# A change to a kernel

A Trainium2 kernel in Tile for eight cores. Each change is traced through the code before it is run; then its result is given, and at the end why.

## The inputs

From the reference program:

~~~python
kernel_name = 'mk_seq_postln_d1_jaxref_r4_1a34f2'
~~~

The reference program's inputs, by name, type and shape, before any split over the cores:

~~~text
L0_attn_x: bfloat16 [4, 1024, 256]
L0_attn_Wq: bfloat16 [256, 256]
L0_attn_Wk: bfloat16 [256, 256]
L0_attn_Wv: bfloat16 [256, 256]
L0_attn_Wo: bfloat16 [256, 256]
L0_ffn_ln_w: bfloat16 [256]
L0_ffn_ln_b: bfloat16 [256]
L0_ffn_router_w: bfloat16 [256, 8]
L0_ffn_gate_w: bfloat16 [8, 256, 512]
L0_ffn_up_w: bfloat16 [8, 256, 512]
L0_ffn_down_w: bfloat16 [8, 512, 256]
L0_ffn_sh_gate: bfloat16 [256, 512]
L0_ffn_sh_up: bfloat16 [256, 512]
L0_ffn_sh_down: bfloat16 [512, 256]
~~~

## The kernel

This version passes the check below. Parts that the changes do not touch are left out, as marked.

~~~python
import numpy as np
import ml_dtypes
import concourse.bass as bass
import concourse.tile as tile
from concourse import mybir
DT = mybir.dt
F32, BF, F16, F32R, U32, I32 = DT.float32, DT.bfloat16, DT.float16, DT.float32r, DT.uint32, DT.int32
A = mybir.AluOpType
ACTF = mybir.ActivationFunctionType
AX = mybir.AxisListType
EPS = 1e-5
SWAP = [(i + 16) % 32 for i in range(32)]
def input_shard_spec():
    return {"L0_attn_x": (("core_a", "core_b"), None, None)}
def _tables():
    inv = (1.0 / np.float32(10000.0) ** (np.arange(0, 16, 2, dtype=np.float32) / np.float32(16))).astype(np.float32)
    ang = (np.arange(1024, dtype=np.float32)[:, None] * inv[None, :]).astype(np.float32)
    ang = np.repeat(ang, 2, axis=-1)
    cs = np.concatenate([np.cos(ang), np.sin(ang)], axis=1).astype(np.float32).T
    tabk = np.ascontiguousarray(np.tile(cs, (4, 1)))
    tabq = np.stack([tabk[:, 0::2], tabk[:, 1::2]])
    k = np.arange(128)[:, None]
    q = np.arange(64)[None, :]
    mask = np.stack([(k <= 2 * q + h).astype(np.float32) for h in range(2)])
# ... lines 25 to 33 left out
def kernel(tc, ins, outs):
# ... lines 35 to 47 left out
    cf = np.concatenate([
        eye,
        np.tile(np.arange(8), (128, 1)),
        np.tile(64 * np.arange(8) + 64, (128, 1)),
        p + 128 * np.arange(8)[None, :],
        np.tile(8 + np.arange(7), (128, 1)),
        np.tile(64 * (1 + np.arange(7)), (128, 8)),
# ... lines 55 to 57 left out
    d_iota = nc.inline_tensor(np.tile(np.arange(960), (128, 1)).astype(np.float16), name="d_iota")
    h = nc.sync.partition_id() % 2
    x = ins["L0_attn_x"][0]
    ET = mybir.EngineType
# ... lines 62 to 69 left out
    ):
        cnt_ = [0]
        def nm(s):
            cnt_[0] += 1
            return f"{s}_{cnt_[0]}"
        def SB(dt=F32):
            return psS.tile([128, 2, 512 if dt == F32 else 1024], dt, name=nm("S"), tag="S")
        def OB(dt=F32):
            return psO.tile([128, 512 if dt == F32 else 1024], dt, name=nm("O"), tag="O")
        def MB(dt=F32):
            return psM.tile([128, 512 if dt == F32 else 1024], dt, name=nm("M"), tag="M")
        nc.scalar.preload_act_table_set("exp_and_others")
        iota = wp.tile([128, 960], F16, name="iota")
        warm = iota[:, 0:512].bitcast(BF)
        nc.vector.memset(warm, 0.0)
        def heat(n, ps):
            for _ in range(n):
                nc.tensor.matmul(ps, lhsT=warm[:, 0:128], rhs=warm, start=True, stop=True, skip_group_check=True)
        wqk = wp.tile([128, 2, 2, 256], BF, name="wqk")
        ca = wp.tile([128, 384], BF, name="ca")
        ident, sel = ca[:, 0:128], ca[:, 128:384]
        xrow = wp.tile([128, 8, 256], BF, name="xrow")
        xown = wp.tile([128, 4, 1, 256], BF, name="xown")
        tabk = wp.tile([128, 1024], F32, name="tabk")
        tabq = wp.tile([128, 576], F32, name="tabq")
        mask = tabq[:, 256:320]
        wv = wp.tile([128, 2, 256], BF, name="wv")
        wo = wp.tile([128, 2, 256], BF, name="wo")
# ... lines 98 to 112 left out
        cft = wp.tile([128, cf.shape[1]], F32, name="cft")
# ... lines 114 to 117 left out
        cbt = wp.tile([128, 256], BF, name="cbt")
        nc.sync.dma_start(out=cbt[:], in_=d_cb[:, :])
        trius, ones = cbt[:, 0:128], cbt[:, 128:256]
        lnrow = wp.tile([1, 512], BF, name="lnrow")
        nc.sync.dma_start(out=lnrow[:, 0:256], in_=ins["L0_ffn_ln_w"].rearrange("(o d) -> o d", o=1))
        nc.sync.dma_start(out=lnrow[:, 256:512], in_=ins["L0_ffn_ln_b"].rearrange("(o d) -> o d", o=1))
        lnc = wp.tile([128, 2, 2], BF, name="lnc")
        nc.sync.dma_start(out=lnc[:, 0], in_=ins["L0_ffn_ln_w"].rearrange("(t p) -> p t", p=128))
        nc.sync.dma_start(out=lnc[:, 1], in_=ins["L0_ffn_ln_b"].rearrange("(t p) -> p t", p=128))
        wrb = wp.tile([128, 2, 8], BF, name="wrb")
        nc.sync.dma_start(out=wrb[:], in_=ins["L0_ffn_router_w"].rearrange("(t p) e -> p t e", p=128))
        shg = wp.tile([128, 2, 2, 512], BF, name="shg")
        nc.sync.dma_start(out=shg[:, 0], in_=ins["L0_ffn_sh_gate"].rearrange("(t p) i -> p t i", p=128))
        nc.sync.dma_start(out=shg[:, 1], in_=ins["L0_ffn_sh_up"].rearrange("(t p) i -> p t i", p=128))
        nc.sync.dma_start(out=iota[:], in_=d_iota[:, :])
        shd = wp.tile([128, 4, 256], BF, name="shd")
        nc.sync.dma_start(out=shd[:], in_=ins["L0_ffn_sh_down"].rearrange("(t p) d -> p t d", p=128))
        wex = wp.tile([128, 8, 3072], BF, name="wex")
# ... lines 136 to 139 left out
        wpad = wp.tile([128, 2, 2, 512], BF, name="wpad")
        wvT = wp.tile([128, 2, 256], BF, name="wvT")
        wopad = wp.tile([128, 2, 16, 32], BF, name="wopad")
        xT = wp.tile([128, 2, 1024], BF, name="xT")
        xoT = wp.tile([128, 2, 512], BF, name="xoT")
        k32 = wp.tile([128, 4, 512], F32, name="k32")
        k32r = wp.tile([128, 4, 1024], F32R, name="k32r")
        qf = wp.tile([128, 4, 256], F32, name="qf")
        qr = wp.tile([128, 4, 256], F32R, name="qr")
        v32 = wp.tile([128, 8, 16, 32], F32, name="v32")
        woT = wp.tile([128, 4, 256], F32, name="woT")
        woTr = wp.tile([128, 4, 256], F32R, name="woTr")
        lnwb = wp.tile([128, 512], F32, name="lnwb")
        lncf = wp.tile([128, 2, 2], F32, name="lncf")
        wr = wp.tile([128, 2, 8], F32, name="wr")
        attnT = wp.tile([128, 4, 256], F32, name="attnT")
        attnR = wp.tile([128, 4, 256], F32R, name="attnR")
        Pb = wp.tile([128, 3, 4, 512], F32, name="Pb")
        chk = wp.tile([128, 8], F32, name="chk")
        x1 = wp.tile([128, 4, 256], F32, name="x1")
        xs = wp.tile([128, 4, 256], BF, name="xs")
        xfTb = wqk[:].rearrange("p a b c -> p (a b c)").rearrange("p (t f) -> p t f", t=2)
        lg = wp.tile([128, 4, 8], F32, name="lg")
        m8 = wp.tile([128, 4, 8], F32, name="m8")
        i8 = wp.tile([128, 4, 8], U32, name="i8")
        idx = wp.tile([128, 4], F32, name="idx")
        ohb = wp.tile([128, 4, 8], BF, name="ohb")
        score = wp.tile([128, 4], F32, name="score")
        nc.gpsimd.memset(v32[:, :, :, 16:20], 0.0)
        nc.gpsimd.memset(v32[:, :, :, 20:32], 1.0)
        for g in range(4):
            nc.gpsimd.memset(v32[:, :, 4 * g:4 * g + 4, 16 + g:17 + g], 1.0)
        nc.gpsimd.memset(wopad[:], 0.0)
        heat(6, psO.tile([128, 512], F32, name=nm("heat"), tag="O")[:])
        def wprep(t):
            ps = SB()
            for w in range(2):
                for dh in range(2):
                    nc.tensor.matmul(ps[:, w, 256 * dh:256 * dh + 256], lhsT=wqk[:, w, t, 128 * dh:128 * dh + 128], rhs=sel, start=(dh == 0), stop=True, skip_group_check=True)
            return ps
        def wprep_out(t, ps):
            nc.vector.tensor_copy(wpad[:, 0, :, 256 * t:256 * t + 256], ps[:, 0, :].rearrange("p (a b) -> p a b", a=2))
            nc.scalar.copy(wpad[:, 1, :, 256 * t:256 * t + 256], ps[:, 1, :].rearrange("p (a b) -> p a b", a=2))
        def transp(src_blocks, ps):
            n = len(src_blocks)
            pv = ps[:, 0:256 * n].rearrange("p (a b) -> p a b", a=2)
            for dh in range(2):
                for i, s in enumerate(src_blocks):
                    nc.tensor.transpose(pv[:, dh, 128 * i:128 * i + 128], s[:, 128 * dh:128 * dh + 128], ident)
            return pv
        def vproj(j, ps):
            pv = ps[:].rearrange("p (j c) -> p j c", j=2)
            for jj in range(2):
                for dh in range(2):
                    nc.tensor.matmul(pv[:, jj, :], lhsT=xT[:, dh, 128 * (j + jj):128 * (j + jj) + 128], rhs=wvT[:, dh, :], start=(jj == 0 and dh == 0), stop=(dh == 1), skip_group_check=True)
            nc.scalar.copy(v32[:, j:j + 2, :, 0:16], pv.rearrange("p j (h c) -> p j h c", h=16))
        def proj(ps, w, g, src):
            for dh in range(2):
                nc.tensor.matmul(ps, lhsT=wpad[:, w, dh, 128 * g:128 * g + 128], rhs=src[:, dh, :], start=(dh == 0), stop=(dh == 1))
        def ropeq(ps, g, tab, dst):
            qt = wk.tile([128, 256], F32, name=nm("qt"), tag="y")
            qs = wk.tile([128, 256], F32, name=nm("qs"), tag="z")
            nc.vector.tensor_tensor(out=qt[:], in0=ps, in1=tab, op=A.mult)
            nc.vector.stream_shuffle(out=qs[:], in_=qt[:], mask=SWAP)
            nc.gpsimd.tensor_tensor(out=dst, in0=qt[:], in1=qs[:], op=A.add)
# ... lines 205 to 212 left out
        def qk0(g, pq, pk):
            proj(pq, 0, g, xoT[:, :, 0:256])
            proj(pk, 1, g, xT[:, :, 0:512])
# ... lines 216 to 219 left out
        for dh in range(2):
            for t in range(2):
                nc.tensor.transpose(pvv[:, dh, 128 * t:128 * t + 128], wv[:, t, 128 * dh:128 * dh + 128], ident)
        qt0 = wk.tile([128, 256], F32, name=nm("qt"), tag="y")
        qs0 = wk.tile([128, 256], F32, name=nm("qs"), tag="z")
        nc.vector.tensor_tensor(out=qt0[:], in0=ps0[:, 0, 0:256], in1=tabq[:, 0:256], op=A.mult)
        nc.vector.tensor_tensor(out=k32[:, 0, 0:256], in0=ps0[:, 1, 0:256], in1=tabk[:, 0:256], op=A.mult)
        nc.vector.stream_shuffle(out=qs0[:], in_=qt0[:], mask=SWAP)
# ... lines 228 to 235 left out
        def st_pair(w, gs, src, tab, dst):
            S = {}
            def pe():
                S["ps"] = MB()
                for i, g in enumerate(gs):
                    proj2(S["ps"][:, 256 * i:256 * i + 256], w, g, src, i == 0)
            def post():
                for i, g in enumerate(gs):
                    ropeq(S["ps"][:, 256 * i:256 * i + 256], g, tab, dst[:, g, :])
            return (pe, post)
        def proj2(ps, w, g, src, first):
            for dh in range(2):
                nc.tensor.matmul(ps, lhsT=wpad[:, w, dh, 128 * g:128 * g + 128], rhs=src[:, dh, :], start=(first and dh == 0), stop=(dh == 1), skip_group_check=True)
        def st_k0(g, bank=MB):
            S = {}
            def pe():
                S["ps"] = bank()
                proj(S["ps"][:], 1, g, xT[:, :, 0:512])
            def post():
                nc.vector.tensor_tensor(out=k32[:, g, :], in0=S["ps"][:], in1=tabk[:, 0:512], op=A.mult)
            return (pe, post)
        def st_k(g):
            S = {}
            def pe():
                S["ps"] = MB()
                proj(S["ps"][:], 1, g, xT[:, :, 512:1024])
                nc.gpsimd.tensor_copy(k32r[:, g, 0:512], k32[:, g, :])
            def post():
                nc.vector.tensor_tensor(out=k32r[:, g, 512:1024], in0=S["ps"][:], in1=tabk[:, 512:1024], op=A.mult)
            return (pe, post)
        def st_v(j):
            S = {}
            def pe():
                S["ps"] = MB()
                pv = S["pv"] = S["ps"][:].rearrange("p (j c) -> p j c", j=2)
                for jj in range(2):
                    for dh in range(2):
                        nc.tensor.matmul(pv[:, jj, :], lhsT=xT[:, dh, 128 * (j + jj):128 * (j + jj) + 128], rhs=wvT[:, dh, :], start=(jj == 0 and dh == 0), stop=(dh == 1), skip_group_check=True)
            def post():
                nc.scalar.copy(v32[:, j:j + 2, :, 0:16], S["pv"].rearrange("p j (h c) -> p j h c", h=16))
            return (pe, post)
        def st_tr(dst, blocks, eng):
            S = {}
            def pe():
                S["pv"] = transp(blocks, MB(BF))
            def post():
                n = 64 * len(blocks)
                nc.scalar.copy(dst[:, :, 0:n], S["pv"][:, :, 0:n])
                nc.vector.tensor_copy(dst[:, :, n:2 * n], S["pv"][:, :, n:2 * n])
            return (pe, post)
        def st_wo():
            S = {}
            def pe():
                wf = wopad[:].rearrange("p t h c -> p t (h c)")
                ps = MB(BF)
                pv = S["pv"] = ps[:].rearrange("p (g c) -> p g c", g=4)
                for g in range(4):
                    for t in range(2):
                        nc.tensor.transpose(pv[:, g, 128 * t:128 * t + 128], wf[:, t, 128 * g:128 * g + 128], ident)
            def post():
                nc.vector.tensor_copy(woT[:], S["pv"])
                nc.gpsimd.tensor_copy(woTr[:], woT[:])
            return (pe, post)
        def st_ln():
            S = {}
            def pe():
                S["ps"] = MB()
                nc.tensor.matmul(S["ps"][:], lhsT=ones[0:1, :], rhs=lnrow[:], start=True, stop=True)
            def post():
                nc.scalar.copy(lnwb[:], S["ps"][:])
                nc.vector.tensor_copy(lncf[:], lnc[:])
                nc.vector.tensor_copy(wr[:], wrb[:])
            return (pe, post)
        def post_steps(T, early):
            S = {}
# ... lines 311 to 314 left out
            def wo_mm(gs):
                for g in gs:
                    nc.tensor.matmul(S["ps"][:, 0:256], lhsT=at[:, g, c:c + 128], rhs=wt[:, g, :], start=(g == 0), stop=(g == 3))
            def pe0():
                S["ps"] = bank()
                wo_mm([0, 1])
            def pe1():
                wo_mm([2, 3])
            def stats():
                S["y"] = wk.tile([128, 256], F32, name=nm("y"), tag="y")
                nc.vector.tensor_tensor(out=S["y"][:], in0=S["ps"][:, 0:256], in1=xown[:, T, 0, :], op=A.add)
                st = wk.tile([128, 6], F32, name=nm("st"), tag="st")
                S["mv"] = wk.tile([128, 2], F32, name=nm("mv"), tag="mv")
                nc.vector.bn_stats(out=st[:], in_=S["y"][:])
                nc.vector.bn_aggr(out=S["mv"][:], in_=st[:])
                vv = wk.tile([128, 2], F32, name=nm("vv"), tag="vv")
                nc.vector.tensor_scalar(vv[:, 0:1], S["mv"][:, 1:2], 1.0 + EPS, EPS * EPS, op0=A.mult, op1=A.add)
                nc.vector.tensor_scalar(vv[:, 1:2], S["mv"][:, 1:2], EPS, None, op0=A.add)
                S["rs"] = wk.tile([128, 2], F32, name=nm("rs"), tag="rs")
                nc.gpsimd.tensor_tensor(out=S["rs"][:], in0=vv[:], in1=mhalf[:, 0:2], op=A.pow)
            def zed():
                S["z"] = wk.tile([128, 256], F32, name=nm("z"), tag="z")
                nc.vector.tensor_scalar(S["z"][:], S["y"][:], S["mv"][:, 0:1], S["rs"][:, 0:1], op0=A.subtract, op1=A.mult)
            def x1f():
                nc.vector.tensor_scalar(x1[:, T, :], S["y"][:], S["mv"][:, 0:1], S["rs"][:, 1:2], op0=A.subtract, op1=A.mult)
            def xfrow():
                S["xf"] = wk.tile([128, 256], F32, name=nm("xf"), tag="xf")
                nc.gpsimd.tensor_tensor(out=S["xf"][:], in0=S["z"][:], in1=lnwb[:, 0:256], op=A.mult)
                nc.gpsimd.tensor_tensor(out=S["xf"][:], in0=S["xf"][:], in1=lnwb[:, 256:512], op=A.add)
            def pe_tr():
                S["pt"] = bank()
                for dh in range(2):
                    nc.tensor.transpose(S["pt"][:, 128 * dh:128 * dh + 128], S["z"][:, 128 * dh:128 * dh + 128], identf)
            def xft():
                S["xfT"] = wk.tile([128, 256], F32, name=nm("xfT"), tag="xfT")[:].rearrange("p (a b) -> p a b", a=2)
                for dh in range(2):
                    if early or dh == 1:
                        nc.vector.tensor_scalar(S["xfT"][:, dh, :], S["pt"][:, 128 * dh:128 * dh + 128], lncf[:, 0, dh:dh + 1], lncf[:, 1, dh:dh + 1], op0=A.mult, op1=A.add)
                    else:
                        nc.scalar.activation(S["xfT"][:, dh, :], S["pt"][:, 128 * dh:128 * dh + 128], ACTF.Identity, scale=lncf[:, 0, dh:dh + 1], bias=lncf[:, 1, dh:dh + 1])
            def xfb():
                (nc.gpsimd.tensor_copy if early else nc.scalar.copy)(xfTb[:, :, 128 * T:128 * T + 128], S["xfT"])
            def pe_lg():
                S["pl"] = bank()
                for dh in range(2):
                    nc.tensor.matmul(S["pl"][:, 0:8], lhsT=S["xfT"][:, dh, :], rhs=wr[:, dh, :], start=(dh == 0), stop=(dh == 1))
            def pick():
                nc.vector.tensor_copy(lg[:, T, :], S["pl"][:, 0:8])
                nc.vector.max(out=m8[:, T, :], in_=lg[:, T, :])
                nc.vector.max_index(out=i8[:, T, :], in_max=m8[:, T, :], in_values=lg[:, T, :])
                nc.vector.tensor_copy(idx[:, T:T + 1], i8[:, T, 0:1])
                nc.vector.tensor_scalar(ohb[:, T, :], iotae, idx[:, T:T + 1], None, op0=A.is_equal)
            def scoring():
                nc.scalar.activation(score[:, T:T + 1], m8[:, T, 0:1], ACTF.Tanh, scale=0.5)
                nc.gpsimd.tensor_scalar(score[:, T:T + 1], score[:, T:T + 1], 0.5, 0.5, op0=A.mult, op1=A.add)
                nc.gpsimd.tensor_scalar(xs[:, T, :], S["xf"][:], score[:, T:T + 1], None, op0=A.mult)
            return dict(pe0=pe0, pe1=pe1, stats=stats, zed=zed, x1=x1f, xfrow=xfrow, pe_tr=pe_tr, xft=xft, xfb=xfb, pe_lg=pe_lg, pick=pick, scoring=scoring)
        mid = xrow[:].rearrange("p j d -> p (j d)").rearrange("p (t f) -> p t f", t=4)
        def st_shared(it):
            S = {}
            def pe():
                ps = S["ps"] = MB()
                for gu in range(2):
                    for dh in range(2):
                        nc.tensor.matmul(ps[:, gu * 256:gu * 256 + 256], lhsT=shg[:, gu, dh, 128 * it:128 * it + 128], rhs=xfTb[:, dh, 0:256], start=(gu == 0 and dh == 0), stop=(dh == 1), skip_group_check=True)
            def post():
                ps = S["ps"]
                sg = wk.tile([128, 512], F32, name=nm("sg"), tag="sg")
                nc.scalar.activation(sg[:, 0:256], ps[:, 0:256], ACTF.Tanh, scale=0.5)
                nc.vector.scalar_tensor_tensor(sg[:, 0:256], sg[:, 0:256], 1.0, ps[:, 0:256], op0=A.add, op1=A.mult)
                nc.vector.scalar_tensor_tensor(mid[:, it, 0:256], sg[:, 0:256], 0.5, ps[:, 256:512], op0=A.mult, op1=A.mult)
            return (pe, post)
        def norm_early(T):
            sl = attnT[:, :, 128 * T:128 * T + 128]
            den = wk.tile([128, 256], F32, name=nm("dene"), tag="den")[:, 0:128]
            rec = wk.tile([128, 256], F32, name=nm("rece"), tag="rec")[:, 0:128]
            rb = wk.tile([128, 512], F32, name=nm("rb"), tag="sg")
            def a():
                nc.vector.tensor_reduce(out=den, in_=sl.rearrange("p g q -> p q g"), axis=AX.X, op=A.add)
                nc.vector.reciprocal(out=rec, in_=den)
            def b():
                for g in range(4):
                    nc.vector.stream_shuffle(out=rb[:, 128 * g:128 * g + 128], in_=rec, mask=[16 + g] * 32)
                nc.gpsimd.tensor_tensor(out=sl, in0=sl, in1=rb[:].rearrange("p (g q) -> p g q", g=4), op=A.mult)
                junk = wk.tile([128, 256], BF, name=nm("jke"), tag="jk", bufs=1)
                nc.vector.scalar_tensor_tensor(junk[:, 0:128], den, 1e-3, rec, op0=A.mult, op1=A.add, accum_out=chk[:, T:T + 1])
            return a, b
        def pieces(q0, q1, js):
            r = []
            for j in js:
                a = max(q0, 64 * j)
                r.append((j, a, q1 - a))
            return r
        plan = [(0, 128, [[0, 1]], 0), (128, 256, [[0, 1, 2, 3]], 1), (256, 512, [[4, 7], [5, 6], [0, 1], [2, 3]], 2)]
        units = []
# ... lines 410 to 413 left out
        def emit_qk(u):
            U = units[u]
            Sa, Sb = SB(), SB()
            U["S"] = (Sa, Sb)
            off = 0
            for i, (j, a, w) in enumerate(U["pcs"]):
                for hh in range(4):
                    r = slice(32 * hh, 32 * hh + 32)
                    if U["ti"] == 2:
                        l, rr = k32r[r, U["g"], 128 * j:128 * j + 128], qr[r, U["g"], a - 256:a - 256 + w]
                    else:
                        l, rr = k32[r, U["g"], 128 * j:128 * j + 128], qf[r, U["g"], a:a + w]
                    nc.tensor.matmul((Sa, Sb)[hh // 2][:, hh % 2, off:off + w], lhsT=l, rhs=rr, start=(i == 0), stop=True, skip_group_check=True)
                off += w
            U["w"] = off
        def emit_exp(u):
            U = units[u]
            P = U["P"] = Pb[:, u % 3]
            for i in range(2):
                nc.scalar.activation(P[:, 2 * i:2 * i + 2, 0:U["w"]], U["S"][i][:, :, 0:U["w"]], ACTF.Exp, scale=0.25)
        def emit_mask(u):
            U = units[u]
            P = U["P"]
            offs = []
            off = 0
            for (j, a, w) in U["pcs"]:
                if a == 64 * j:
                    offs.append(off)
                off += w
            if not offs:
                return
            st = offs[1] - offs[0]
            for i in range(2):
                if offs[0] + 2 * st <= 512:
                    v = P[:, 2 * i:2 * i + 2, offs[0]:offs[0] + 2 * st].rearrange("p h (k c) -> p h k c", k=2)[:, :, :, 0:64]
                else:
                    v = P[:, 2 * i:2 * i + 2, offs[0] - st + 64:offs[1] + 64].rearrange("p h (k c) -> p h k c", k=2)[:, :, :, st - 64:st]
                (nc.gpsimd if i == 0 else nc.vector).tensor_tensor(out=v, in0=v, in1=mask[:, None, None, :].to_broadcast([128, 2, 2, 64]), op=A.mult)
        Ocur = {}
        def emit_pv(u):
            U = units[u]
            if U["first"]:
                Ocur["O"] = OB()
            O = Ocur["O"]
            off = 0
            n = len(U["pcs"])
            for i, (j, a, w) in enumerate(U["pcs"]):
                for hh in range(4):
                    nc.tensor.matmul(O[32 * hh:32 * hh + 32, a - U["q0"]:a - U["q0"] + w], lhsT=v32[:, j, 4 * U["g"] + hh, :], rhs=U["P"][:, hh, off:off + w], start=(U["first"] and i == 0), stop=(U["last"] and i == n - 1), skip_group_check=True)
                off += w
            if not U["last"]:
                return None
            g = U["g"]
            def drain_early():
                nc.scalar.copy(attnT[:, g, U["q0"]:U["q1"]], O[:, 0:128])
            def drain():
                osb = wk.tile([128, 256], F32, name=nm("osb"), tag="osb", bufs=1)
                den = wk.tile([128, 256], F32, name=nm("den"), tag="den")
                rec = wk.tile([128, 256], F32, name=nm("rec"), tag="rec")
                nc.scalar.copy(osb[:], O[:, 0:256])
                nc.vector.stream_shuffle(out=den[:], in_=osb[:], mask=[16 + g] * 32)
                nc.vector.reciprocal(out=rec[:], in_=den[:])
                (nc.gpsimd if g < 3 else nc.vector).tensor_tensor(out=attnR[:, g, :], in0=osb[:], in1=rec[:], op=A.mult)
                junk = wk.tile([128, 256], BF, name=nm("jk"), tag="jk", bufs=1)
                nc.vector.scalar_tensor_tensor(junk[:], den[:], 1e-3, rec[:], op0=A.mult, op1=A.add, accum_out=chk[:, 2 + g:3 + g])
            return drain_early if U["ti"] < 2 else drain
        nc.gpsimd.tensor_copy(wopad[:, :, :, 0:16], wo[:].rearrange("p t (h c) -> p t h c", h=16))
        def seq(*fs):
            def f():
                for g in fs:
                    if g is not None:
                        g()
            return f
        n0, n1 = norm_early(0), norm_early(1)
        p0, p1 = post_steps(0, True), post_steps(1, True)
        steps = [
            st_v(0),
            st_k0(3),
            st_v(2),
            st_tr(xT[:, :, 512:1024], [xrow[:, j, :] for j in range(4, 8)], "m"),
            st_tr(xoT[:, :, 256:512], [xown[:, t, 0, :] for t in range(2, 4)], "m"),
# ... lines 495 to 505 left out
        sh = [st_shared(it) for it in range(4)]
        steps += [
            (k2[0], seq(k2[1], n0[1])),
            (q23[0], seq(q23[1], n1[0])),
# ... lines 510 to 519 left out
        steps += sh
        NU = len(units)
        emit_qk(0)
        pre = [st_pair(0, (2, 3), xoT[:, :, 0:256], tabq[:, 0:256], qf), st_k0(2, OB)]
        for f in pre:
            f[0]()
        later = [f[1] for f in pre]
        for u in range(NU):
            emit_exp(u)
# ... lines 529 to 531 left out
            emit_mask(u)
            if u + 1 < NU:
                emit_qk(u + 1)
            if steps:
# ... lines 536 to 544 left out
        d = emit_pv(NU - 1)
        for f in later:
            f()
        d()
        while steps:
            pe, post = steps.pop(0)
            pe()
            post and post()
        p2, p3 = post_steps(2, False), post_steps(3, False)
        p2["pe0"](), p2["pe1"](), p3["pe0"](), p3["pe1"]()
        p2["stats"](), p3["stats"](), p2["zed"]()
        p2["pe_tr"](), p2["xft"](), p3["zed"](), p3["pe_tr"](), p3["xft"]()
        p2["pe_lg"](), p3["pe_lg"](), p2["xfrow"](), p2["xfb"](), p3["xfrow"](), p3["xfb"]()
        p2["pick"](), p3["pick"](), p2["scoring"](), p3["scoring"]()
        p2["x1"](), p3["x1"]()
        shs = []
        for i2 in range(2):
            ps = SB()
            shs.append(ps)
            for i in range(2):
                it = 2 * i2 + i
                for gu in range(2):
                    for dh in range(2):
                        nc.tensor.matmul(ps[:, i, 256 * gu:256 * gu + 256], lhsT=shg[:, gu, dh, 128 * it:128 * it + 128], rhs=xfTb[:, dh, 256:512], start=(gu == 0 and dh == 0), stop=(dh == 1), skip_group_check=True)
        sgs = []
        for i2 in range(2):
            sg = wk.tile([128, 512], F32, name=nm("sgb"), tag="sg")
            sgs.append(sg)
            nc.scalar.activation(sg[:].rearrange("p (a b) -> p a b", a=2), shs[i2][:, :, 0:256], ACTF.Tanh, scale=0.5)
        ps = MB()
        for T in range(4):
            for t in range(T + 1):
                nc.tensor.matmul(ps[:, 8 * T:8 * T + 8], lhsT=(trius if t == T else ones), rhs=ohb[:, t, :], start=(T == 0 and t == 0), stop=(t == T), skip_group_check=True)
        for t in range(4):
            nc.tensor.matmul(ps[:, 32:40], lhsT=ones, rhs=ohb[:, t, :], start=False, stop=(t == 3), skip_group_check=True)
        rank = ps[:, 0:32]
        cnt = ps[:, 32:40]
        nv = wk.tile([128, 8, 7], F32, name="nv")
        nc.vector.tensor_tensor(out=nv[:], in0=cnt[:, :, None].to_broadcast([128, 8, 7]), in1=thr, op=A.is_gt)
        nov = wk.tile([128, 8], F32, name="nov")
        nc.vector.tensor_reduce(out=nov[:], in_=nv[:], axis=AX.X, op=A.add)
        cum = wp.tile([128, 9], F32, name="cum")
        nc.gpsimd.memset(cum[:, 0:1], 8.0)
        nc.vector.tensor_tensor_scan(out=cum[:, 1:9], data0=ones[:, 0:8], data1=nov[:], initial=8.0, op0=A.mult, op1=A.add)
        adj = wk.tile([128, 8], F32, name="adj")
        nc.vector.scalar_tensor_tensor(adj[:], cum[:, 0:8], 64.0, e64p, op0=A.mult, op1=A.subtract)
        sl = wk.tile([128, 4, 8], F32, name="sl")
        slf = sl[:].rearrange("p t e -> p (t e)")
        nc.vector.scalar_tensor_tensor(sl[:], rank.rearrange("p (t e) -> p t e", t=4), 64.0, adj[:, None, :].to_broadcast([128, 4, 8]), op0=A.is_ge, op1=A.mult)
        nc.vector.tensor_tensor(out=slf, in0=slf, in1=rank, op=A.add)
        nc.vector.tensor_tensor(out=sl[:], in0=sl[:], in1=ohb[:], op=A.mult)
        sl1 = wk.tile([128, 4], F32, name="sl1")
        nc.vector.tensor_reduce(out=sl1[:], in_=sl[:], axis=AX.X, op=A.add)
        slot = wk.tile([128, 4], F32, name="slot")
        nc.vector.scalar_tensor_tensor(slot[:], idx[:], 64.0, sl1[:], op0=A.mult, op1=A.add)
        ovw = wk.tile([1, 7, 8], F32, name="ovw")
        nc.vector.tensor_tensor(out=ovw[:], in0=cum[0:1, None, 0:8].to_broadcast([1, 7, 8]), in1=ovid[0:1, :, None].to_broadcast([1, 7, 8]), op=A.is_le)
        ove = wk.tile([1, 7], F32, name="ove")
        ovi = wk.tile([1, 7], I32, name="ovi")
        kb = k32r[:].bitcast(BF).rearrange("p g f -> p (g f)")
        Pd = kb[:, 0:3840].rearrange("p (t f) -> p t f", t=4)
        xsT = xT
        for T in range(4):
            nc.vector.tensor_scalar(Pd[:, T, :], iota[:], slot[:, T:T + 1], None, op0=A.is_equal)
# ... lines 609 to 620 left out
        pdS = SB()
        pds = [pdS[:, 0, 0:480], pdS[:, 1, 0:480], OB()[:, 0:480], MB()[:, 0:480]]
        for T in range(4):
# ... lines 624 to 626 left out
        nc.scalar.copy(xsT[:, :, 0:480], pdS[:, :, 0:480])
        nc.scalar.copy(xsT[:, 0, 480:960], pds[2])
        nc.scalar.copy(xsT[:, 1, 480:960], pds[3])
        for i2 in range(2):
            sv = sgs[i2][:].rearrange("p (a b) -> p a b", a=2)
            nc.vector.scalar_tensor_tensor(sv, sv, 1.0, shs[i2][:, :, 0:256], op0=A.add, op1=A.mult)
            nc.vector.scalar_tensor_tensor(mid[:, 2 * i2:2 * i2 + 2, 256:512], sv, 0.5, shs[i2][:, :, 256:512], op0=A.mult, op1=A.mult)
        srow = wp.tile([128, 512], F16, name="srow")
        PT = qf[:].bitcast(BF).rearrange("p g f -> p (g f)")
        PT2 = qr[:].bitcast(BF).rearrange("p g f -> p (g f)")
        PTs = [(PT if s < 4 else PT2)[:, 512 * (s % 4):512 * (s % 4) + 512] for s in range(8)]
        acc = SB()
        accs = [acc[:, T // 2, 256 * (T % 2):256 * (T % 2) + 256] for T in range(4)]
        def shared_down():
            for T in range(4):
                for it in range(4):
                    nc.tensor.matmul(accs[T], lhsT=mid[:, it, 128 * T:128 * T + 128], rhs=shd[:, it, :], start=(T % 2 == 0 and it == 0), stop=False, skip_group_check=True)
# ... lines 644 to 647 left out
        def gate_up(w2):
            nw = 2 if w2 < 7 else 1
            ps = SB()
            for k in range(nw):
                w = 2 * w2 + k
                for gu in range(2):
                    for it in range(4):
                        for dh in range(2):
                            o = 1024 * gu + 512 * dh + 128 * it
                            nc.tensor.matmul(ps[:, gu, 256 * k + 64 * it:256 * k + 64 * it + 64], lhsT=wts[w][:, o:o + 128], rhs=xsT[:, dh, 64 * w:64 * w + 64], start=(k == 0 and it == 0 and dh == 0), stop=(dh == 1), skip_group_check=True)
            n = 256 * nw
            sg = wk.tile([128, 512], F32, name=nm("sgx"), tag="sg")
            nc.scalar.activation(sg[:, 0:n], ps[:, 0, 0:n], ACTF.Silu)
            md = wk.tile([128, 512], BF, name=nm("md"), tag="md")
            nc.vector.tensor_tensor(out=md[:, 0:n], in0=ps[:, 1, 0:n], in1=sg[:, 0:n], op=A.mult)
            mds[w2] = md
        def down(w2):
            nw = 2 if w2 < 7 else 1
            md = mds[w2]
            psy = OB() if w2 % 2 else MB()
            for it in range(4):
                for k in range(nw):
                    nc.tensor.matmul(psy[64 * k:64 * k + 64, 0:256], lhsT=md[:, 256 * k + 64 * it:256 * k + 64 * it + 64], rhs=wts[2 * w2 + k][:, 2048 + 256 * it:2048 + 256 * it + 256], start=(it == 0), stop=(it == 3), skip_group_check=True)
            nc.scalar.copy(ys[0:64 * nw, w2, :], psy[0:64 * nw, 0:256])
            nc.vector.tensor_scalar(PTs[w2], srow[:], slotid[:, w2:w2 + 1], None, op0=A.is_equal)
        def comb(w2):
            for T in range(4):
                nc.tensor.matmul(accs[T], lhsT=PTs[w2][:, 128 * T:128 * T + 128], rhs=ys[:, w2, :], start=False, stop=(w2 == 7), skip_group_check=True)
        gate_up(0)
        psr = OB()
        for T in range(4):
# ... lines 679 to 681 left out
        shared_down()
        down(0)
        for w2 in range(2, 8):
# ... lines 685 to 688 left out
        comb(6)
        comb(7)
# ... lines 691 to 693 left out
        with tc.collective(replica_groups=[list(range(8))], shared_outs=[every], sems=4) as cc:
            fin = {}
            def fin_a(T):
                y = attnT[:, T, :]
                nc.vector.scalar_tensor_tensor(y, x1[:, T, :], 2.0, accs[T], op0=A.mult, op1=A.add)
                st = wk.tile([128, 6], F32, name=nm("sto"), tag="st")
                mv = wk.tile([128, 2], F32, name=nm("mvo"), tag=f"mvo{T}")
                nc.vector.bn_stats(out=st[:], in_=y)
                nc.vector.bn_aggr(out=mv[:], in_=st[:])
                rs = wk.tile([128, 1], F32, name=nm("rso"), tag=f"rso{T}")
                nc.vector.tensor_scalar(rs[:], mv[:, 1:2], EPS, None, op0=A.add)
                nc.gpsimd.tensor_tensor(out=rs[:], in0=rs[:], in1=mhalf[:, 0:1], op=A.pow)
                fin[T] = (y, mv, rs)
            def fin_b(T):
                y, mv, rs = fin[T]
                nc.vector.tensor_scalar(res[:, T, :], y, mv[:, 0:1], rs[:], op0=A.subtract, op1=A.mult)
                cc.remote_dma_broadcast_einops(every[:, T], res[:, T, :], remote_sem=cc.sems[T], repeat="R p f -> S p R f")
# ... lines 711 to 720 left out
~~~

## The check

Each version is built for the chip and then run in the instruction-level simulator with its race detector on. The run must end, and the outputs must be finite and agree with the reference within bounds. A version can fail by a data race, a semaphore race, a deadlock, NaN or inf, wrong values, a read of memory that it has not written, or a refusal by the build. The simulator fills memory that was never written with NaN and refuses most reads of bytes that still belong to an earlier tile. Tile gives a tile its slot at its first write; tiles of one tag take their slots in the order in which the code first writes them, while other ready work may be reordered; a deadlock over slots is found when the kernel is built.

## Change 1, to the kernel above

~~~diff
--- before.py
+++ after.py
@@ -79,12 +79,13 @@
         def MB(dt=F32):
             return psM.tile([128, 512 if dt == F32 else 1024], dt, name=nm("M"), tag="M")
         nc.scalar.preload_act_table_set("exp_and_others")
-        iota = wp.tile([128, 960], F16, name="iota")
-        warm = iota[:, 0:512].bitcast(BF)
+        srow = wp.tile([128, 512], F16, name="srow")
+        warm = srow[:].bitcast(BF)
         nc.vector.memset(warm, 0.0)
         def heat(n, ps):
             for _ in range(n):
-                nc.tensor.matmul(ps, lhsT=warm[:, 0:128], rhs=warm, start=True, stop=True, skip_group_check=True)
+                nc.tensor.matmul(ps, lhsT=warm[:, 0:128], rhs=warm[:, 0:ps.shape[-1]], start=True, stop=True, skip_group_check=True)
+        heat(7, OB()[:])
         wqk = wp.tile([128, 2, 2, 256], BF, name="wqk")
         ca = wp.tile([128, 384], BF, name="ca")
         ident, sel = ca[:, 0:128], ca[:, 128:384]
@@ -129,7 +130,6 @@
         shg = wp.tile([128, 2, 2, 512], BF, name="shg")
         nc.sync.dma_start(out=shg[:, 0], in_=ins["L0_ffn_sh_gate"].rearrange("(t p) i -> p t i", p=128))
         nc.sync.dma_start(out=shg[:, 1], in_=ins["L0_ffn_sh_up"].rearrange("(t p) i -> p t i", p=128))
-        nc.sync.dma_start(out=iota[:], in_=d_iota[:, :])
         shd = wp.tile([128, 4, 256], BF, name="shd")
         nc.sync.dma_start(out=shd[:], in_=ins["L0_ffn_sh_down"].rearrange("(t p) d -> p t d", p=128))
         wex = wp.tile([128, 8, 3072], BF, name="wex")
@@ -170,7 +170,6 @@
         for g in range(4):
             nc.gpsimd.memset(v32[:, :, 4 * g:4 * g + 4, 16 + g:17 + g], 1.0)
         nc.gpsimd.memset(wopad[:], 0.0)
-        heat(6, psO.tile([128, 512], F32, name=nm("heat"), tag="O")[:])
         def wprep(t):
             ps = SB()
             for w in range(2):
@@ -293,7 +292,7 @@
                     for t in range(2):
                         nc.tensor.transpose(pv[:, g, 128 * t:128 * t + 128], wf[:, t, 128 * g:128 * g + 128], ident)
             def post():
-                nc.vector.tensor_copy(woT[:], S["pv"])
+                nc.scalar.copy(woT[:], S["pv"])
                 nc.gpsimd.tensor_copy(woTr[:], woT[:])
             return (pe, post)
         def st_ln():
@@ -315,6 +314,8 @@
             def wo_mm(gs):
                 for g in gs:
                     nc.tensor.matmul(S["ps"][:, 0:256], lhsT=at[:, g, c:c + 128], rhs=wt[:, g, :], start=(g == 0), stop=(g == 3))
+            def set_ps(ps):
+                S["ps"] = ps
             def pe0():
                 S["ps"] = bank()
                 wo_mm([0, 1])
@@ -368,22 +369,22 @@
                 nc.scalar.activation(score[:, T:T + 1], m8[:, T, 0:1], ACTF.Tanh, scale=0.5)
                 nc.gpsimd.tensor_scalar(score[:, T:T + 1], score[:, T:T + 1], 0.5, 0.5, op0=A.mult, op1=A.add)
                 nc.gpsimd.tensor_scalar(xs[:, T, :], S["xf"][:], score[:, T:T + 1], None, op0=A.mult)
-            return dict(pe0=pe0, pe1=pe1, stats=stats, zed=zed, x1=x1f, xfrow=xfrow, pe_tr=pe_tr, xft=xft, xfb=xfb, pe_lg=pe_lg, pick=pick, scoring=scoring)
+            return dict(set=set_ps, pe0=pe0, pe1=pe1, stats=stats, zed=zed, x1=x1f, xfrow=xfrow, pe_tr=pe_tr, xft=xft, xfb=xfb, pe_lg=pe_lg, pick=pick, scoring=scoring)
         mid = xrow[:].rearrange("p j d -> p (j d)").rearrange("p (t f) -> p t f", t=4)
-        def st_shared(it):
-            S = {}
-            def pe():
-                ps = S["ps"] = MB()
+        def shared_gu(half, i2):
+            ps = SB()
+            for i in range(2):
+                it = 2 * i2 + i
                 for gu in range(2):
                     for dh in range(2):
-                        nc.tensor.matmul(ps[:, gu * 256:gu * 256 + 256], lhsT=shg[:, gu, dh, 128 * it:128 * it + 128], rhs=xfTb[:, dh, 0:256], start=(gu == 0 and dh == 0), stop=(dh == 1), skip_group_check=True)
-            def post():
-                ps = S["ps"]
-                sg = wk.tile([128, 512], F32, name=nm("sg"), tag="sg")
-                nc.scalar.activation(sg[:, 0:256], ps[:, 0:256], ACTF.Tanh, scale=0.5)
-                nc.vector.scalar_tensor_tensor(sg[:, 0:256], sg[:, 0:256], 1.0, ps[:, 0:256], op0=A.add, op1=A.mult)
-                nc.vector.scalar_tensor_tensor(mid[:, it, 0:256], sg[:, 0:256], 0.5, ps[:, 256:512], op0=A.mult, op1=A.mult)
-            return (pe, post)
+                        nc.tensor.matmul(ps[:, i, 256 * gu:256 * gu + 256], lhsT=shg[:, gu, dh, 128 * it:128 * it + 128], rhs=xfTb[:, dh, 256 * half:256 * half + 256], start=(gu == 0 and dh == 0), stop=(dh == 1), skip_group_check=True)
+            return ps
+        def shared_silu(ps):
+            sg = wk.tile([128, 512], F32, name=nm("sgb"), tag="sg")
+            nc.scalar.activation(sg[:].rearrange("p (a b) -> p a b", a=2), ps[:, :, 0:256], ACTF.Silu)
+            return sg
+        def shared_mul(half, i2, ps, sg):
+            nc.vector.tensor_tensor(out=mid[:, 2 * i2:2 * i2 + 2, 256 * half:256 * half + 256], in0=ps[:, :, 256:512], in1=sg[:].rearrange("p (a b) -> p a b", a=2), op=A.mult)
         def norm_early(T):
             sl = attnT[:, :, 128 * T:128 * T + 128]
             den = wk.tile([128, 256], F32, name=nm("dene"), tag="den")[:, 0:128]
@@ -405,7 +406,7 @@
                 a = max(q0, 64 * j)
                 r.append((j, a, q1 - a))
             return r
-        plan = [(0, 128, [[0, 1]], 0), (128, 256, [[0, 1, 2, 3]], 1), (256, 512, [[4, 7], [5, 6], [0, 1], [2, 3]], 2)]
+        plan = [(0, 128, [[0, 1]], 0), (128, 256, [[0, 1, 2, 3]], 1), (256, 512, [[4, 7], [0, 1], [5, 6], [2, 3]], 2)]
         units = []
         for (q0, q1, cs, ti) in plan:
             for g in range(4):
@@ -450,6 +451,24 @@
                     v = P[:, 2 * i:2 * i + 2, offs[0] - st + 64:offs[1] + 64].rearrange("p h (k c) -> p h k c", k=2)[:, :, :, st - 64:st]
                 (nc.gpsimd if i == 0 else nc.vector).tensor_tensor(out=v, in0=v, in1=mask[:, None, None, :].to_broadcast([128, 2, 2, 64]), op=A.mult)
         Ocur = {}
+        osbs = []
+        late = {}
+        def norm_late_a():
+            late["den"] = wk.tile([128, 256], F32, name=nm("denl"), tag="den")
+            late["rec"] = wk.tile([128, 256], F32, name=nm("recl"), tag="rec")
+            nc.gpsimd.tensor_tensor(out=late["den"][:], in0=osbs[0][:], in1=osbs[1][:], op=A.add)
+            nc.vector.scalar_tensor_tensor(late["den"][:], osbs[2][:], 1e-30, late["den"][:], op0=A.add, op1=A.add)
+        def norm_late_b():
+            nc.vector.reciprocal(out=late["rec"][:], in_=late["den"][:])
+        def norm_late_c():
+            rb = wk.tile([128, 512], F32, name=nm("rbl"), tag="sg")
+            rb2 = wk.tile([128, 512], F32, name=nm("rbl"), tag="sg")
+            for g in range(3):
+                r = (rb[:, 0:256], rb[:, 256:512], rb2[:, 0:256])[g]
+                nc.vector.stream_shuffle(out=r, in_=late["rec"][:], mask=[16 + g] * 32)
+                nc.gpsimd.tensor_tensor(out=attnR[:, g, :], in0=osbs[g][:], in1=r, op=A.mult)
+            junk = wk.tile([128, 256], BF, name=nm("jk"), tag="jk", bufs=1)
+            nc.vector.scalar_tensor_tensor(junk[:], late["den"][:], 1e-3, late["rec"][:], op0=A.mult, op1=A.add, accum_out=chk[:, 2:3])
         def emit_pv(u):
             U = units[u]
             if U["first"]:
@@ -467,15 +486,9 @@
             def drain_early():
                 nc.scalar.copy(attnT[:, g, U["q0"]:U["q1"]], O[:, 0:128])
             def drain():
-                osb = wk.tile([128, 256], F32, name=nm("osb"), tag="osb", bufs=1)
-                den = wk.tile([128, 256], F32, name=nm("den"), tag="den")
-                rec = wk.tile([128, 256], F32, name=nm("rec"), tag="rec")
+                osb = wk.tile([128, 256], F32, name=nm("osb"), tag="osb", bufs=3) if g < 3 else wk.tile([128, 256], F32, name=nm("osb"), tag="xfT")
                 nc.scalar.copy(osb[:], O[:, 0:256])
-                nc.vector.stream_shuffle(out=den[:], in_=osb[:], mask=[16 + g] * 32)
-                nc.vector.reciprocal(out=rec[:], in_=den[:])
-                (nc.gpsimd if g < 3 else nc.vector).tensor_tensor(out=attnR[:, g, :], in0=osb[:], in1=rec[:], op=A.mult)
-                junk = wk.tile([128, 256], BF, name=nm("jk"), tag="jk", bufs=1)
-                nc.vector.scalar_tensor_tensor(junk[:], den[:], 1e-3, rec[:], op0=A.mult, op1=A.add, accum_out=chk[:, 2 + g:3 + g])
+                osbs.append(osb)
             return drain_early if U["ti"] < 2 else drain
         nc.gpsimd.tensor_copy(wopad[:, :, :, 0:16], wo[:].rearrange("p t (h c) -> p t h c", h=16))
         def seq(*fs):
@@ -503,7 +516,6 @@
         lnst = st_ln()
         steps[-1] = (lnst[0], seq(lnst[1], n0[0]))
         k2, k3, q23 = st_k(2), st_k(3), st_pair(0, (2, 3), xoT[:, :, 256:512], tabq[:, 320:576], qr)
-        sh = [st_shared(it) for it in range(4)]
         steps += [
             (k2[0], seq(k2[1], n0[1])),
             (q23[0], seq(q23[1], n1[0])),
@@ -517,19 +529,22 @@
             (p0["pe_lg"], seq(p0["pick"], p0["scoring"])),
             (p1["pe_lg"], seq(p1["pick"], p1["scoring"])),
         ]
-        steps += sh
         NU = len(units)
+        late_at = {NU - 3: norm_late_a, NU - 2: norm_late_b, NU - 1: norm_late_c}
         emit_qk(0)
         pre = [st_pair(0, (2, 3), xoT[:, :, 0:256], tabq[:, 0:256], qf), st_k0(2, OB)]
         for f in pre:
             f[0]()
         later = [f[1] for f in pre]
         for u in range(NU):
+            if u:
+                emit_mask(u - 1)
             emit_exp(u)
             nxt = []
             for f in later:
                 f()
-            emit_mask(u)
+            if u in late_at:
+                late_at[u]()
             if u + 1 < NU:
                 emit_qk(u + 1)
             if steps:
@@ -542,44 +557,66 @@
                 if d:
                     nxt.insert(0, d)
             later = nxt
+        emit_mask(NU - 1)
         d = emit_pv(NU - 1)
         for f in later:
             f()
         d()
-        while steps:
-            pe, post = steps.pop(0)
-            pe()
-            post and post()
+        assert not steps
+        iota = wopad[:].rearrange("p t h c -> p (t h c)")[:, 0:960].bitcast(F16)
+        nc.sync.dma_start(out=iota, in_=d_iota[:, :])
+        nc.scalar.preload_act_table_set("silu_and_others")
+        shA = [shared_gu(0, 0), shared_gu(0, 1)]
+        ya = SB()
+        yps = [ya[:, 0, 0:256], ya[:, 1, 0:256]]
+        for i in range(2):
+            for g in range(3):
+                nc.tensor.matmul(yps[i], lhsT=attnR[:, g, 128 * i:128 * i + 128], rhs=woTr[:, g, :], start=(g == 0), stop=False)
+        osb = osbs[3]
+        den = wk.tile([128, 256], F32, name=nm("den"), tag="den")
+        rec = wk.tile([128, 256], F32, name=nm("rec"), tag="rec")
+        nc.vector.stream_shuffle(out=den[:], in_=osb[:], mask=[19] * 32)
+        sga = []
+        for i in range(2):
+            c = slice(128 * i, 128 * i + 128)
+            nc.vector.reciprocal(out=rec[:, c], in_=den[:, c])
+            nc.vector.tensor_tensor(out=attnR[:, 3, c], in0=osb[:, c], in1=rec[:, c], op=A.mult)
+            if i == 0:
+                heat(3, OB()[:])
+            nc.tensor.matmul(yps[i], lhsT=attnR[:, 3, c], rhs=woTr[:, 3, :], start=False, stop=True)
+            sga.append(shared_silu(shA[i]))
         p2, p3 = post_steps(2, False), post_steps(3, False)
-        p2["pe0"](), p2["pe1"](), p3["pe0"](), p3["pe1"]()
-        p2["stats"](), p3["stats"](), p2["zed"]()
-        p2["pe_tr"](), p2["xft"](), p3["zed"](), p3["pe_tr"](), p3["xft"]()
-        p2["pe_lg"](), p3["pe_lg"](), p2["xfrow"](), p2["xfb"](), p3["xfrow"](), p3["xfb"]()
-        p2["pick"](), p3["pick"](), p2["scoring"](), p3["scoring"]()
-        p2["x1"](), p3["x1"]()
-        shs = []
-        for i2 in range(2):
-            ps = SB()
-            shs.append(ps)
-            for i in range(2):
-                it = 2 * i2 + i
-                for gu in range(2):
-                    for dh in range(2):
-                        nc.tensor.matmul(ps[:, i, 256 * gu:256 * gu + 256], lhsT=shg[:, gu, dh, 128 * it:128 * it + 128], rhs=xfTb[:, dh, 256:512], start=(gu == 0 and dh == 0), stop=(dh == 1), skip_group_check=True)
-        sgs = []
-        for i2 in range(2):
-            sg = wk.tile([128, 512], F32, name=nm("sgb"), tag="sg")
-            sgs.append(sg)
-            nc.scalar.activation(sg[:].rearrange("p (a b) -> p a b", a=2), shs[i2][:, :, 0:256], ACTF.Tanh, scale=0.5)
+        p2["set"](yps[0]), p3["set"](yps[1])
+        shared_mul(0, 0, shA[0], sga[0])
+        p2["stats"]()
+        heat(5, MB()[:])
+        p3["stats"]()
+        p2["zed"]()
+        p2["pe_tr"](), p2["xft"]()
+        p3["zed"]()
+        heat(2, OB()[:])
+        p3["pe_tr"](), p3["xft"]()
+        p2["pe_lg"]()
+        p2["xfrow"](), p2["xfb"]()
+        p2["pick"]()
+        p3["pe_lg"]()
+        p3["xfrow"](), p3["xfb"]()
+        p3["pick"]()
+        shB = [shared_gu(1, 0)]
+        p2["scoring"](), p3["scoring"]()
+        sgs = [shared_silu(shB[0])]
         ps = MB()
         for T in range(4):
             for t in range(T + 1):
                 nc.tensor.matmul(ps[:, 8 * T:8 * T + 8], lhsT=(trius if t == T else ones), rhs=ohb[:, t, :], start=(T == 0 and t == 0), stop=(t == T), skip_group_check=True)
         for t in range(4):
             nc.tensor.matmul(ps[:, 32:40], lhsT=ones, rhs=ohb[:, t, :], start=False, stop=(t == 3), skip_group_check=True)
+        shared_mul(0, 1, shA[1], sga[1])
+        shB.append(shared_gu(1, 1))
+        sgs.append(shared_silu(shB[1]))
         rank = ps[:, 0:32]
         cnt = ps[:, 32:40]
-        nv = wk.tile([128, 8, 7], F32, name="nv")
+        nv = wp.tile([128, 8, 7], F32, name="nv")
         nc.vector.tensor_tensor(out=nv[:], in0=cnt[:, :, None].to_broadcast([128, 8, 7]), in1=thr, op=A.is_gt)
         nov = wk.tile([128, 8], F32, name="nov")
         nc.vector.tensor_reduce(out=nov[:], in_=nv[:], axis=AX.X, op=A.add)
@@ -588,7 +625,7 @@
         nc.vector.tensor_tensor_scan(out=cum[:, 1:9], data0=ones[:, 0:8], data1=nov[:], initial=8.0, op0=A.mult, op1=A.add)
         adj = wk.tile([128, 8], F32, name="adj")
         nc.vector.scalar_tensor_tensor(adj[:], cum[:, 0:8], 64.0, e64p, op0=A.mult, op1=A.subtract)
-        sl = wk.tile([128, 4, 8], F32, name="sl")
+        sl = wp.tile([128, 4, 8], F32, name="sl")
         slf = sl[:].rearrange("p t e -> p (t e)")
         nc.vector.scalar_tensor_tensor(sl[:], rank.rearrange("p (t e) -> p t e", t=4), 64.0, adj[:, None, :].to_broadcast([128, 4, 8]), op0=A.is_ge, op1=A.mult)
         nc.vector.tensor_tensor(out=slf, in0=slf, in1=rank, op=A.add)
@@ -597,7 +634,7 @@
         nc.vector.tensor_reduce(out=sl1[:], in_=sl[:], axis=AX.X, op=A.add)
         slot = wk.tile([128, 4], F32, name="slot")
         nc.vector.scalar_tensor_tensor(slot[:], idx[:], 64.0, sl1[:], op0=A.mult, op1=A.add)
-        ovw = wk.tile([1, 7, 8], F32, name="ovw")
+        ovw = wp.tile([1, 7, 8], F32, name="ovw")
         nc.vector.tensor_tensor(out=ovw[:], in0=cum[0:1, None, 0:8].to_broadcast([1, 7, 8]), in1=ovid[0:1, :, None].to_broadcast([1, 7, 8]), op=A.is_le)
         ove = wk.tile([1, 7], F32, name="ove")
         ovi = wk.tile([1, 7], I32, name="ovi")
@@ -605,7 +642,7 @@
         Pd = kb[:, 0:3840].rearrange("p (t f) -> p t f", t=4)
         xsT = xT
         for T in range(4):
-            nc.vector.tensor_scalar(Pd[:, T, :], iota[:], slot[:, T:T + 1], None, op0=A.is_equal)
+            nc.vector.tensor_scalar(Pd[:, T, :], iota, slot[:, T:T + 1], None, op0=A.is_equal)
         nc.vector.tensor_reduce(out=ove[:], in_=ovw[:], axis=AX.X, op=A.add)
         nc.vector.tensor_scalar(ovi[:], ove[:], -1.0, None, op0=A.add)
         vb = v32[:].bitcast(BF).rearrange("p j h c -> p (j h c)")
@@ -620,23 +657,21 @@
                 nc.sync.dma_start(out=wov[k], in_=wex[:, bass.ds(r, 1), :].rearrange("p o f -> p (o f)"))
         pdS = SB()
         pds = [pdS[:, 0, 0:480], pdS[:, 1, 0:480], OB()[:, 0:480], MB()[:, 0:480]]
+        heat(2, pds[0])
         for T in range(4):
             for c in range(2):
                 for dh in range(2):
                     nc.tensor.matmul(pds[2 * c + dh], lhsT=xs[:, T, 128 * dh:128 * dh + 128], rhs=Pd[:, T, 480 * c:480 * c + 480], start=(T == 0), stop=(T == 3))
-        nc.scalar.copy(xsT[:, :, 0:480], pdS[:, :, 0:480])
-        nc.scalar.copy(xsT[:, 0, 480:960], pds[2])
-        nc.scalar.copy(xsT[:, 1, 480:960], pds[3])
         for i2 in range(2):
-            sv = sgs[i2][:].rearrange("p (a b) -> p a b", a=2)
-            nc.vector.scalar_tensor_tensor(sv, sv, 1.0, shs[i2][:, :, 0:256], op0=A.add, op1=A.mult)
-            nc.vector.scalar_tensor_tensor(mid[:, 2 * i2:2 * i2 + 2, 256:512], sv, 0.5, shs[i2][:, :, 256:512], op0=A.mult, op1=A.mult)
-        srow = wp.tile([128, 512], F16, name="srow")
+            shared_mul(1, i2, shB[i2], sgs[i2])
+        for c in range(2):
+            nc.scalar.copy(xsT[:, 0, 480 * c:480 * c + 480], pds[2 * c])
+            nc.vector.tensor_copy(xsT[:, 1, 480 * c:480 * c + 480], pds[2 * c + 1])
+        p2["x1"](), p3["x1"]()
         PT = qf[:].bitcast(BF).rearrange("p g f -> p (g f)")
         PT2 = qr[:].bitcast(BF).rearrange("p g f -> p (g f)")
         PTs = [(PT if s < 4 else PT2)[:, 512 * (s % 4):512 * (s % 4) + 512] for s in range(8)]
-        acc = SB()
-        accs = [acc[:, T // 2, 256 * (T % 2):256 * (T % 2) + 256] for T in range(4)]
+        accs = []
         def shared_down():
             for T in range(4):
                 for it in range(4):
@@ -670,8 +705,8 @@
                     nc.tensor.matmul(psy[64 * k:64 * k + 64, 0:256], lhsT=md[:, 256 * k + 64 * it:256 * k + 64 * it + 64], rhs=wts[2 * w2 + k][:, 2048 + 256 * it:2048 + 256 * it + 256], start=(it == 0), stop=(it == 3), skip_group_check=True)
             nc.scalar.copy(ys[0:64 * nw, w2, :], psy[0:64 * nw, 0:256])
             nc.vector.tensor_scalar(PTs[w2], srow[:], slotid[:, w2:w2 + 1], None, op0=A.is_equal)
-        def comb(w2):
-            for T in range(4):
+        def comb(w2, Ts=range(4)):
+            for T in Ts:
                 nc.tensor.matmul(accs[T], lhsT=PTs[w2][:, 128 * T:128 * T + 128], rhs=ys[:, w2, :], start=False, stop=(w2 == 7), skip_group_check=True)
         gate_up(0)
         psr = OB()
@@ -679,6 +714,8 @@
             nc.tensor.matmul(psr[:, 128 * T:128 * T + 128], lhsT=slot[:, T:T + 1].to_broadcast([128, 128]), rhs=identf, start=(T == 0), stop=True, skip_group_check=True)
         nc.scalar.copy(srow[:], psr[:])
         gate_up(1)
+        acc = SB()
+        accs += [acc[:, T // 2, 256 * (T % 2):256 * (T % 2) + 256] for T in range(4)]
         shared_down()
         down(0)
         for w2 in range(2, 8):
@@ -686,8 +723,9 @@
             down(w2 - 1)
             comb(w2 - 2)
         down(7)
-        comb(6)
-        comb(7)
+        for T in range(4):
+            comb(6, [T])
+            comb(7, [T])
         res = wpad[:, 0].rearrange("p a (t f) -> p (a t) f", f=256)
         every = kb.rearrange("p (t r f) -> p t r f", t=4, r=8)
         ov = [out[b].rearrange("(t p two) d -> p t two d", p=128, two=2) for b in range(4)]
~~~

### Trace

1. The hunks in order.
   - `srow` becomes the first fp16 tile and `warm` aliases it. `heat` slices `rhs` to `ps.shape[-1]`, and `heat(7, OB()[:])` moves up.
   - The `iota` tile, its early DMA and the old `heat(6, …)` go.
   - `woT` is copied by ScalarE.
   - `set_ps` is added. `st_shared` becomes `shared_gu`/`shared_silu`/`shared_mul` (tag S, tag sg, `mid`).
   - `plan` reorders the last group's chunks.
   - `norm_late_a/b/c` are added (tags den, rec, sg, jk). `drain` only copies into `osb` (bufs=3, or tag xfT for g=3).
   - `steps += sh` goes, the masks move one trip later, and `assert not steps` appears.
   - The tail is rewritten: `iota` on `wopad`, `ya`, `yps`, heats, `shA`, `shB`.
   - `nv`, `sl`, `ovw` move to `wp`. The `xsT` copies are split over two engines, and `x1` moves later.
   - `accs` is filled after `gate_up(1)`. `comb` takes `Ts`.

2. Who writes `warm` before the first heat? `nc.vector.memset(warm, 0.0)` covers 512 elements, all of `srow`. `heat(2, pds[0])` has 480 columns and reads `warm[:, 0:480]`, so the shapes match. The later `nc.scalar.copy(srow[:], psr[:])` follows every heat in the code; it is a write-after-read on one tile, which Tile tracks. The PT comparisons come after that copy. Closed.

3. Is the new `iota` legal and written? `wopad` has 2*16*32 = 1024 bf16 elements; 960 are taken and viewed as fp16, the same width. The DMA `out=iota, in_=d_iota` is emitted after the loop. `wopad`'s readers are `st_wo`'s transposes, in `steps`, which must be empty by then. `Pd` reads `iota` after the DMA. Closed if `steps` empties.

4. Does `assert not steps` hold? Units: 4*1 + 4*1 + 4*4 = 24, so NU = 24, and `if steps:` stands in each trip. Five entries are printed first; the left-out part before `lnst` has at most eight lines, one of them needed to close the list, which gives about 12 entries. The second list runs from the `k2` entry to the `p1["pe_lg"]` entry: 11 lines. That makes about 23 against 24 trips. With the four old `sh` entries the total was 27, which suits the removed `while`. The exact pop line is left out; the count fits.

5. Does the mask still precede its reader? Trip 0 does exp(0) and no mask. Trip 1 does mask(0), exp(1), then emits the previous unit's pv. A middle trip 12 does mask(11) first. After the loop come `emit_mask(NU - 1)` and then `emit_pv(NU - 1)`. As only NU-1 remains after the loop, trip u emits pv(u-1). `Pb[:, u % 3]` gives neighbouring units different thirds. Closed.

6. Does the new `plan` order harm accumulation? The first chunk is still [4,7]: piece 4 spans columns 0 to 256 of O with start, and piece 7 adds 64 columns. [0,1], [5,6], [2,3] add on, and the last is unchanged. K and V blocks needed by [0,1] are produced in the same or earlier steps than those for [4,7]. Closed.

7. Are `osbs[0..2]` filled when `norm_late_a` runs at trip 21? Group g=2 ends at unit 8+11 = 19. Its pv is emitted at trip 20, its drain is placed in `nxt`, and it runs in `later` at trip 21, before `late_at[u]()`. All three exist. Trip 22 takes the reciprocal and trip 23 writes `attnR[:, 0:3]`. `osb` has three slots for three live tiles. Closed with no trip to spare.

8. Are the combined denominators right? V columns 16 to 19 are 0 except column 16+g, which is 1. So per quadrant, row 16 sums to den0, row 17 to den1, row 18 to den2, and row 19 to 1e-30, whose reciprocal 1e30 is finite. Rows 20 to 31 hold den sums. Rows 0 to 15 hold value sums, which are never selected; an exact zero there is improbable. Shuffle masks 16, 17, 18 choose the right rows. Group 3 uses mask 19 of its own `osb`. The junk accumulator reaches about 2.6e32, still finite. `chk[:, 3:6]` loses its writes; no printed line reads `chk`, and a reader in a left-out line cannot be excluded.

9. Can the slots of tag S lock? The order is shA0, shA1, ya, shB0, shB1, pdS. Take two slots as the tightest case (two banks each). `ya` needs shA0 released by `shared_mul(0, 0)`, which is emitted after ya's matmuls. Does that mul depend on `ya`? Its inputs are shA0 and `sga[0]`, and the silu reads shA0 only. Both run on other engines than ya's matmuls, and nothing ahead of them in their engines' written order needs `ya`. No cycle.

10. Tag sg: rb, rb2, sga0, sga1, sgs0, sgs1. Each is freed by gpsimd multiplies or by a `shared_mul` that does not wait on a later sg tile. The xfT slot of `osbs[3]` is freed by its shuffle and two multiplies, before p2's and p3's tiles need it. Closed.

11. PSUM flags: `yps[0]` and `yps[1]` sit in different banks of `ya`, each started at g=0 and closed by g=3. The Trainium skill's PSUM page says a start clears bits over the written bank only, so the two open groups do not disturb each other, and the heats go to other tiles. In `pds[0]` the heat's zeros are dropped by the start at T=0. In `shared_gu` each bank has one start, and gu=1 overwrites cleared columns.

12. Values: the old tanh form gave 0.5*(tanh(x/2)+1)*x, which is silu; `ACTF.Silu` times the up half is the same product. `shared_mul` has one PSUM input and one SBUF input, as the VectorE rule in that PSUM page asks. `mid` indices 2*i2+i and the half offsets match `shared_down`. The `xsT` copies map `pds[2*c+dh]` to row dh, block c, in agreement with the matmuls.

13. Gpsimd: every new operand (`osbs`, `den`, `r`, `attnR`) is in SBUF. `x1` needs `y`, `mv`, `rs`, which no later tile of their tags takes before it. `accs` is filled before `shared_down`; `comb(6,[T])` then `comb(7,[T])` keeps the order per T. Is "silu_and_others" a known set name? The Trainium skill does not list it, but Silu was already used and the naming pattern fits.

14. Space: osb +2048 B, iota −1920 B, and `nv`, `sl`, `ovw` leave a pool of several buffers for a single one, so growth is about nil.

15. No fault follows from the printed lines. The riskiest new access is `norm_late_a`'s read of `osbs[2]`, closed by `f()` running in trip 21 before `late_at[u]()`; next is the `ya` slot, closed by `shared_mul(0, 0)` not depending on `ya`. What remains open is the left-out lines (a `chk` reader, the step count). The forecast is a pass.

Verdict before the run: it passes the check (chance of passing: 80 in 100).

### Result

The version passed the check.

## Why change 1 passed

A near version produced NaN or inf:

~~~text
concourse.bass_interp.WorkerFailure: Worker process crashed during simulation: 1 (exit code 1), 2 (exit code 1), 3 (exit code 1), 4 (exit code 1), 5 (exit code 1), 6 (exit code 1), 7 (exit code 1), 8 (exit code 1)
Worker 1 raised bass_rust.NonfiniteError: recl_133_1071 has 1024 nonfinite elements, 3.125%
(The other workers' errors are in this exception's `raised`, and on stderr.)
~~~

From that version to this one (the hunks that bear on the fault; 12 others are left out):

~~~diff
--- before.py
+++ after.py
@@ -456,5 +458,5 @@
             late["rec"] = wk.tile([128, 256], F32, name=nm("recl"), tag="rec")
             nc.gpsimd.tensor_tensor(out=late["den"][:], in0=osbs[0][:], in1=osbs[1][:], op=A.add)
-            nc.gpsimd.tensor_tensor(out=late["den"][:], in0=late["den"][:], in1=osbs[2][:], op=A.add)
+            nc.vector.scalar_tensor_tensor(late["den"][:], osbs[2][:], 1e-30, late["den"][:], op0=A.add, op1=A.add)
         def norm_late_b():
             nc.vector.reciprocal(out=late["rec"][:], in_=late["den"][:])
~~~

The place most likely to break is the shared reciprocal of three groups. The `v32` columns 16 to 19 are zeroed, and then only column `16 + g` of group g's four heads is set to 1.0. In `osbs[0]` to `osbs[2]`, then, rows 16, 17 and 18 of each 32-row block hold one group's denominator each. Row 19 is exactly zero in all three, since column 19 belongs to g=3.

The near version added `osbs[2]` plainly on GpSimd, so row 19 of `den` stayed 0 and its reciprocal was infinite. The message fits: `recl` has 128 × 256 = 32768 elements, and 4 blocks × 1 row × 256 = 1024, the printed 3.125%.

This version writes `nc.vector.scalar_tensor_tensor(late["den"][:], osbs[2][:], 1e-30, late["den"][:], op0=A.add, op1=A.add)`. Row 19 becomes 1e-30 and its reciprocal about 1e30. The masks 16, 17 and 18 never select it. The junk accumulation does read it, reaching about 2.56e32, still finite in fp32. Real denominators absorb 1e-30 unchanged.

In the kernel before the change, `drain` shuffled row `16 + g` over its block before `reciprocal`, so no zero row reached it. The deciding rule is the arithmetic in the code plus the nonfinite check in the message.

The trace in hindsight. The forecast was right. Step 8 decided it: it named row 19, the 1e-30, the finite 1e30 and the unselected rows. Step 15 nevertheless ranked the read of `osbs[2]` as riskiest, although the near run failed at the reciprocal. The recounts hold: 24 units, the g=2 drain at trip 21, 2048 and 1920 bytes. Step 4's entry count, step 5's pv placement and step 6's production order rested on left-out lines. Step 8's "improbable" zero in value rows and step 13's set name were guesses. The pass settles the empty `steps`, the absence of a slot deadlock, the accepted set name, and that no zero denominator arose in this run. It settles nothing about a chip.

To carry over. When per-group reciprocals are merged into one over a summed tile, list every row the reciprocal now covers, unused ones included, and check that each is nonzero and that the accumulators reading it stay finite.
